# A change to a kernel

A Trainium2 kernel in Tile for eight cores. Each change is traced through the code before it is run; then its result is given, and at the end why.

## The inputs

From the reference program:

~~~python
kernel_name = 'mk_conv_preact_d2_conv_nchw128_fa776f'
_drawn_inputs = setup_float32
def setup_float32(seed: int = 0):
    np.random.seed(seed)
    _w = jnp.asarray
    def _rec_inputs():
        import jax
        import jax.numpy as jnp
        _gk = jax.random.key(0)
        x = -0.0003929 + 0.9999 * jax.random.normal(jax.random.fold_in(_gk, 1), (8, 128, 128, 128), jnp.float32)
        return x
    x = _rec_inputs()
    def _L0_conv_setup():
        import jax, jax.numpy as jnp
        import numpy as np
        HEADS = 4
        DIM_HEAD = 32
        DIM = 128
        HIDDEN = HEADS * DIM_HEAD
        key = jax.random.key(0)
        k1, k2, k3, k4 = jax.random.split(key, 4)
        B, C, H, W = (8, DIM, 128, 128)
        x = jax.random.normal(k1, (B, C, H, W), dtype=jnp.float32)
        w_qkv = jax.random.normal(k2, (3 * HIDDEN, DIM), dtype=jnp.float32) * (1.0 / np.sqrt(DIM))
        w_out = jax.random.normal(k3, (DIM, HIDDEN), dtype=jnp.float32) * (1.0 / np.sqrt(HIDDEN))
        b_out = jax.random.normal(k4, (DIM,), dtype=jnp.float32) * 0.01
        return {'x': x, 'w_qkv': w_qkv, 'w_out': w_out, 'b_out': b_out}
    _L0_conv_all = _L0_conv_setup()
    _L0_conv_in = {k: v for k, v in _L0_conv_all.items() if k in ('w_qkv', 'w_out', 'b_out', )}
    del _L0_conv_all
    def _L1_conv_setup():
        import jax, jax.numpy as jnp
        import numpy as np
        K = 3
        OUT = 128
        PAD = K // 2
        key = jax.random.key(0)
        k1, k2 = jax.random.split(key)
        x = jax.random.normal(k1, (32, 128, 56, 56), dtype=jnp.float32)
        weight = jax.random.normal(k2, (K * K * OUT, 128), dtype=jnp.float32) * 0.05
        return {'x': x, 'weight': weight}
    _L1_conv_all = _L1_conv_setup()
    _L1_conv_in = {k: v for k, v in _L1_conv_all.items() if k in ('weight', )}
    del _L1_conv_all
    return {
        "x": x,
        "L0_conv_w_qkv": _L0_conv_in["w_qkv"],
        "L0_conv_w_out": _L0_conv_in["w_out"],
        "L0_conv_b_out": _L0_conv_in["b_out"],
        "L1_conv_weight": _L1_conv_in["weight"],
    }
def setup_float32(seed=0):
    import zlib
    import numpy as np
    out = dict(_drawn_inputs(seed))
    spreads = {}
    factors = {'L0_conv_b_out': 6.295}
    for name, (base, spread) in spreads.items():
        noise = np.random.default_rng([zlib.crc32(name.encode()), seed]).standard_normal(out[name].shape)
        drawn = base * np.exp(spread * noise) if base else spread * noise
        out[name] = jnp.asarray(drawn.astype(out[name].dtype))
    for name, factor in factors.items():
        out[name] = (out[name] * factor).astype(out[name].dtype)
    return out
def setup_inputs():
    return {k: jnp.asarray(v).astype(jnp.bfloat16) for k, v in setup_float32(0).items()}
~~~

## The kernel

This version passes the check below.

~~~python
import numpy as np
import concourse.bass as bass
import concourse.tile as tile
from contextlib import ExitStack
from concourse import mybir
from concourse.libnrt import ArmIdentity
from concourse.kernels.custom_comms.operand import get_peer_info
F32 = mybir.dt.float32
BF = mybir.dt.bfloat16
I32 = mybir.dt.int32
ALU = mybir.AluOpType
ACTF = mybir.ActivationFunctionType
ENG = mybir.EngineType
G = 4
NR = G
R = 128 // G
PX = R * 128
CR = 8
NC = R // CR
CPX = CR * 128
NSLOT = 6
HW = 16384
def input_shard_spec():
    return {}
def _core_of_rank(arm, r):
    want = arm.logical - arm.logical % 8 + r
    base = int(arm) - int(arm) % 8
    for k in range(base, base + 8):
        a = ArmIdentity(k, n=128)
        if a.logical == want:
            return a
    raise AssertionError("no such core")
def kernel(tc, ins, outs):
    nc = tc.nc
    out = outs[0]
    x_in = ins["x"]
    wqkv, wout = ins["L0_conv_w_qkv"], ins["L0_conv_w_out"]
    bout, wconv = ins["L0_conv_b_out"], ins["L1_conv_weight"]
    eye = np.eye(128, dtype=np.float32)
    ga = np.kron(np.eye(32, dtype=np.float32), np.full((4, 4), 0.25, np.float32))
    msk = np.kron(np.eye(4, dtype=np.float32), np.ones((32, 32), np.float32))
    consts = nc.inline_tensor(np.concatenate([eye, ga, msk], 1), name="consts_k")
    import ml_dtypes
    eye_d = nc.inline_tensor(eye.astype(ml_dtypes.bfloat16), name="eye_k")
    edge = np.ones((8, 128, 4), np.float32)
    for r in range(8):
        edge[r, :, 0] = 0.0 if r % G == 0 else 1.0
        edge[r, :, 1] = 0.0 if r % G == G - 1 else 1.0
    edge[:, :, 2:4] = 1.0 - edge[:, :, 0:2]
    edges = nc.inline_tensor(edge, name="edges_k")
    pid = nc.partition_id()
    h = pid % G
    grp = pid // G
    es = ExitStack()
    with es:
        cst = es.enter_context(tc.sbuf_pool(name="cst", bufs=1))
        big = es.enter_context(tc.sbuf_pool(name="big", bufs=1))
        sm = es.enter_context(tc.sbuf_pool(name="sm", bufs=2))
        ps = es.enter_context(tc.psum_pool(name="ps", bufs=1))
        xs = []
        for k in range(NR):
            xk = big.tile([128, R + 2, 128], BF, name=f"x{k}")
            xs.append(xk)
        def load_x(k, parts):
            n = R // parts
            for j in range(parts):
                nc.sync.dma_start(out=xs[k][:, 1 + j * n:1 + (j + 1) * n, :],
                                  in_=x_in[bass.ds(grp * NR + k, 1), :, bass.ds(h * R + j * n, n), :].rearrange("b c h w -> c (b h) w"))
        def load_halo(k):
            for (row, dst) in (((h * R + 127) % 128, 0), ((h * R + R) % 128, R + 1)):
                nc.sync.dma_start(out=xs[k][:, dst, :],
                                  in_=x_in[bass.ds(grp * NR + k, 1), :, bass.ds(row, 1), :].rearrange("b c h w -> c (b h w)"))
        eyeb = cst.tile([128, 128], BF, name="eyeb")
        nc.scalar.dma_start(out=eyeb[:], in_=eye_d[:, :])
        load_x(0, 4)
        ct = cst.tile([128, 384], F32, name="ct")
        nc.scalar.dma_start(out=ct[:], in_=consts[:, :])
        wq_l = cst.tile([128, 3, 128], BF, name="wq_l")
        nc.scalar.dma_start(out=wq_l[:], in_=wqkv[:, :].rearrange("(t d) c -> d t c", t=3))
        load_x(1, 4)
        wo_l = cst.tile([128, 128], BF, name="wo_l")
        nc.scalar.dma_start(out=wo_l[:], in_=wout[:, :])
        bo = cst.tile([128, 1], BF, name="bo")
        nc.scalar.dma_start(out=bo[:], in_=bout[:].rearrange("(c o) -> c o", o=1))
        ed = cst.tile([128, 4], F32, name="ed")
        nc.sync.dma_start(out=ed[:], in_=edges[bass.ds(pid, 1), :, :].rearrange("a p f -> p (a f)"))
        load_halo(0)
        wc_l = cst.tile([128, 9, 128], BF, name="wc_l")
        def load_rest():
            nc.vector.memset(wc_l[:, 0, 0:1], 0.0)
            nc.vector.memset(xs[2][:, 1, 0:1], 0.0)
            nc.sync.dma_start(out=wc_l[:], in_=wconv[:, :].rearrange("(t o) i -> o t i", t=9))
            load_x(2, 4)
            load_halo(1)
            load_x(3, 4)
            load_halo(2)
            load_halo(3)
        eyef, gaf, mskf = ct[:, 0:128], ct[:, 128:256], ct[:, 256:384]
        onesf = cst.tile([128, 128], F32, name="onesf")
        nc.vector.memset(onesf[:], 1.0)
        xTs = []
        for i in range(2):
            xt = big.tile([128, R, 130], BF, name=f"xT{i}")
            nc.vector.memset(xt[:, :, 128:130], 1.0)
            xTs.append(xt)
        xTs = [xTs[k % 2] for k in range(NR)]
        wkT = cst.tile([128, 128], BF, name="wkT")
        wvT = cst.tile([128, 128], BF, name="wvT")
        woT = cst.tile([128, 128], BF, name="woT")
        wcT = cst.tile([128, 9, 128], BF, name="wcT")
        ws = cst.tile([128, 9, 128], BF, name="ws")
        bof = cst.tile([128, 1], F32, name="bof")
        ex1 = [big.tile([128, G, 130], F32, name=f"exa{k}") for k in range(NR)]
        ex2 = [big.tile([128, G, 130], F32, name=f"exb{k}") for k in range(NR)]
        land = [big.tile([128, 7, CPX], BF, name=f"land{s}") for s in range(NSLOT)]
        def weights_early():
            wt_ps = ps.tile([128, 8, 128], BF, name="wt_ps", tag="wk", bufs=3)
            nc.tensor.transpose(wt_ps[:, 0], wq_l[:, 1], eyeb[:])
            nc.vector.tensor_copy(out=wkT[:], in_=wt_ps[:, 0])
        def weights_mid():
            wt_ps = ps.tile([128, 8, 128], BF, name="wt_ps2", tag="wk", bufs=3)
            nc.tensor.transpose(wt_ps[:, 1], wq_l[:, 2], eyeb[:])
            nc.tensor.transpose(wt_ps[:, 2], wo_l[:], eyeb[:])
            nc.vector.tensor_copy(out=wvT[:], in_=wt_ps[:, 1])
            nc.vector.tensor_copy(out=woT[:], in_=wt_ps[:, 2])
            nc.vector.tensor_copy(out=bof[:], in_=bo[:])
        def weights_late(q):
            ctp = ps.tile([128, 8, 128], BF, name="ctp", tag="wk", bufs=3)
            for t in range(3):
                nc.tensor.transpose(ctp[:, t], wc_l[:, q * 3 + t], eyeb[:])
            nc.scalar.copy(out=wcT[:, q * 3:(q + 1) * 3], in_=ctp[:, 0:3])
        def weights_sums():
            wr = cst.tile([128, 3, 3, 128], F32, name="wr")
            wv4 = wcT[:].rearrange("p (a b) o -> p a b o", a=3)
            for (ry, a0, a1) in ((0, 1, 2), (1, 0, 1), (2, 0, 1)):
                nc.gpsimd.tensor_add(out=wr[:, ry], in0=wv4[:, a0], in1=wv4[:, a1])
                if ry == 1:
                    nc.gpsimd.tensor_add(out=wr[:, ry], in0=wr[:, ry], in1=wv4[:, 2])
            ws4 = ws[:].rearrange("p (a b) o -> p a b o", a=3)
            wtmp = cst.tile([128, 3, 128], F32, name="wtmp")
            nc.gpsimd.tensor_add(out=ws4[:, :, 0], in0=wr[:, :, 1], in1=wr[:, :, 2])
            nc.gpsimd.tensor_add(out=wtmp[:], in0=wr[:, :, 0], in1=wr[:, :, 1])
            nc.gpsimd.tensor_copy(out=ws4[:, :, 2], in_=wtmp[:])
            nc.gpsimd.tensor_add(out=ws4[:, :, 1], in0=wtmp[:], in1=wr[:, :, 2])
        st = [dict() for _ in range(NR)]
        def rsqrt16(v, tag):
            y = sm.tile([128, 1], F32, name="y0" + tag)
            nc.vector.tensor_scalar(out=y[:].bitcast(I32), in0=v[:].bitcast(I32), scalar1=-0.5, scalar2=float(0x5f3759df),
                                    op0=ALU.mult, op1=ALU.add)
            for i, c in enumerate((-3.0, -12.0)):
                u = sm.tile([128, 1], F32, name=f"u{i}" + tag)
                nc.vector.scalar_tensor_tensor(out=u[:], in0=y[:], scalar=v[:], in1=y[:], op0=ALU.mult, op1=ALU.mult)
                w = sm.tile([128, 1], F32, name=f"w{i}" + tag)
                nc.vector.scalar_tensor_tensor(out=w[:], in0=u[:], scalar=c, in1=y[:], op0=ALU.add, op1=ALU.mult)
                y = w
            return y
        def stage1(k):
            s = st[k]
            x, xT = xs[k], xTs[k]
            ng = R // 8
            tps = {}
            def t_(g, half):
                if half == 0:
                    tps[g] = ps.tile([128, 8, 128], BF, name="tp", tag="wk", bufs=3)
                for b in range(half * 4, half * 4 + 4):
                    nc.tensor.transpose(tps[g][:, b], x[:, 1 + g * 8 + b, :], eyeb[:])
                if half == 1:
                    if g % 2 == 1:
                        nc.scalar.copy(out=xT[:, g * 8:(g + 1) * 8, 0:128], in_=tps[g][:])
                    else:
                        nc.vector.tensor_copy(out=xT[:, g * 8:(g + 1) * 8, 0:128], in_=tps[g][:])
            def m_(g, half):
                if g == 0 and half == 0:
                    s["gram"] = ps.tile([128, 512], F32, name="gram", tag="acc", bufs=2)
                for b in range(half * 4, half * 4 + 4):
                    blk = g * 8 + b
                    nc.tensor.matmul(s["gram"][:, 0:129], lhsT=xT[:, blk, 0:128], rhs=xT[:, blk, 0:129],
                                     start=(blk == 0), stop=(blk == R - 1))
                if g == ng - 1 and half == 1:
                    nc.vector.tensor_copy(out=ex1[k][:, 0, 0:129], in_=s["gram"][:, 0:129])
            order = [(t_, 0)]
            for g in range(1, ng):
                order += [(t_, g), (m_, g - 1)]
            order += [(m_, ng - 1)]
            return [(lambda f=f, g=g, hf=hf: f(g, hf)) for f, g in order for hf in (0, 1)]
        def stats(k):
            s = st[k]
            def a_():
                gt = sm.tile([128, 129], F32, name="gt")
                nc.vector.tensor_reduce(out=gt[:], in_=ex1[k][:, :, 0:129].rearrange("p g f -> p f g"),
                                        axis=mybir.AxisListType.X, op=ALU.add)
                mE = sm.tile([128, 2], F32, name="mE")
                nc.vector.tensor_scalar(out=mE[:, 0:1], in0=gt[:, 128:129], scalar1=1.0 / HW, scalar2=None, op0=ALU.mult)
                junk = sm.tile([128, 128], F32, name="junk")
                nc.vector.tensor_tensor_reduce(out=junk[:], in0=gt[:, 0:128], in1=eyef, scale=1.0 / HW, scalar=0.0,
                                               op0=ALU.mult, op1=ALU.add, accum_out=mE[:, 1:2])
                s.update(gt=gt, mE=mE)
            def b_():
                mE = s["mE"]
                g1p = ps.tile([128, 512], F32, name="g1p", tag="ms", bufs=1)
                nc.tensor.matmul(g1p[:, 0:2], lhsT=gaf, rhs=mE[:], start=True, stop=True)
                g1 = sm.tile([128, 2], F32, name="g1")
                nc.vector.tensor_copy(out=g1[:], in_=g1p[:, 0:2])
                gsq = sm.tile([128, 1], F32, name="gsq")
                nc.vector.tensor_mul(out=gsq[:], in0=g1[:, 0:1], in1=g1[:, 0:1])
                ve = sm.tile([128, 1], F32, name="ve")
                nc.vector.scalar_tensor_tensor(out=ve[:], in0=g1[:, 1:2], scalar=1e-5, in1=gsq[:], op0=ALU.add, op1=ALU.subtract)
                y = rsqrt16(ve, "a")
                wkTs = sm.tile([128, 128], BF, name="wkTs")
                nc.vector.tensor_scalar(out=wkTs[:], in0=wkT[:], scalar1=y[:], scalar2=0.0625, op0=ALU.mult, op1=ALU.mult)
                r1 = sm.tile([128, 1], F32, name="r1")
                nc.vector.tensor_scalar(out=r1[:], in0=y[:], scalar1=0.0625, scalar2=None, op0=ALU.mult)
                s.update(g1=g1, r1=r1, wkTs=wkTs)
            return [a_, b_]
        def stats_late(k):
            s = st[k]
            def a_():
                mE, g1, r1 = s["mE"], s["g1"], s["r1"]
                dg = sm.tile([128, 3, 128], F32, name="dg", bufs=1)
                nc.vector.tensor_scalar(out=dg[:, 0], in0=eyef, scalar1=mE[:, 0:1], scalar2=None, op0=ALU.mult)
                nc.vector.tensor_scalar(out=dg[:, 1], in0=eyef, scalar1=g1[:, 0:1], scalar2=None, op0=ALU.mult)
                nc.vector.tensor_scalar(out=dg[:, 2], in0=eyef, scalar1=r1[:], scalar2=None, op0=ALU.mult)
                s["dg"] = dg
            def b_():
                mE, g1, r1, gt, dg = s["mE"], s["g1"], s["r1"], s["gt"], s["dg"]
                bcp = ps.tile([128, 512], F32, name="bcp", tag="ms", bufs=1)
                nc.tensor.matmul(bcp[:, 0:384], lhsT=onesf[:], rhs=dg[:].rearrange("p a b -> p (a b)"), start=True, stop=True)
                g1bc = sm.tile([128, 128], F32, name="g1bc")
                nc.scalar.copy(out=g1bc[:], in_=bcp[:, 128:256])
                wqs = sm.tile([128, 128], BF, name="wqs")
                nc.vector.tensor_tensor(out=wqs[:], in0=wq_l[:, 0], in1=bcp[:, 256:384], op=ALU.mult)
                covx = sm.tile([128, 130], F32, name="covx")
                junk2 = sm.tile([128, 128], F32, name="junk2")
                nc.vector.tensor_scalar(out=junk2[:], in0=bcp[:, 0:128], scalar1=mE[:, 0:1], scalar2=None, op0=ALU.mult)
                nc.vector.scalar_tensor_tensor(out=covx[:, 0:128], in0=gt[:, 0:128], scalar=1.0 / HW, in1=junk2[:],
                                               op0=ALU.mult, op1=ALU.subtract)
                nc.vector.tensor_sub(out=covx[:, 128:129], in0=mE[:, 0:1], in1=g1[:, 0:1])
                nc.vector.tensor_copy(out=covx[:, 129:130], in_=g1[:, 0:1])
                gb = sm.tile([128, 1], F32, name="gb")
                nc.vector.tensor_add(out=gb[:], in0=g1[:, 0:1], in1=bof[:])
                s.update(g1bc=g1bc, wqs=wqs, covx=covx, gb=gb)
            return [a_, b_]
        def stage2(k):
            s = st[k]
            x, xT = xs[k], xTs[k]
            ng = R // 4
            eTs = {}
            def k_(g):
                wkTs = s["wkTs"]
                kp = ps.tile([128, 4, 128], F32, name="kp", tag="wk", bufs=3)
                for b in range(4):
                    nc.tensor.matmul(kp[:, b], lhsT=x[:, 1 + g * 4 + b, :], rhs=wkTs[:], start=True, stop=True)
                eTs[g] = big.tile([128, 4, 128], BF, name="eT", bufs=4)
                nc.scalar.activation(out=eTs[g][:], in_=kp[:], func=ACTF.Exp)
            def a_(g):
                if g == 0:
                    s["pacc"] = ps.tile([128, 512], F32, name="pacc", tag="acc", bufs=2)
                for b in range(4):
                    blk = g * 4 + b
                    nc.tensor.matmul(s["pacc"][:, 0:129], lhsT=eTs[g][:, b], rhs=xT[:, blk, 0:129],
                                     start=(blk == 0), stop=(blk == R - 1))
                if g == ng - 1:
                    nc.vector.tensor_copy(out=ex2[k][:, 0, 0:129], in_=s["pacc"][:, 0:129])
            order = [(k_, 0), (k_, 1)]
            for g in range(2, ng):
                order += [(k_, g), (a_, g - 2)]
            order += [(a_, ng - 2), (a_, ng - 1)]
            return [(lambda f=f, g=g: f(g)) for f, g in order]
        def chain(k):
            s = st[k]
            def mt(n, dt=F32):
                return ps.tile([128, n], dt, name="mp", tag="ms", bufs=1)
            def c0():
                P = sm.tile([128, 129], F32, name="P")
                nc.vector.tensor_reduce(out=P[:], in_=ex2[k][:, :, 0:129].rearrange("p g f -> p f g"),
                                        axis=mybir.AxisListType.X, op=ALU.add)
                rS = sm.tile([128, 1], F32, name="rS")
                nc.vector.reciprocal(out=rS[:], in_=P[:, 128:129])
                pn = sm.tile([128, 128], BF, name="pn")
                nc.vector.scalar_tensor_tensor(out=pn[:], in0=P[:, 0:128], scalar=rS[:], in1=s["g1bc"][:],
                                               op0=ALU.mult, op1=ALU.subtract)
                s["pn"] = pn
            def c1():
                pnTp = mt(128, BF)
                nc.tensor.transpose(pnTp[:], s["pn"][:], eyeb[:])
                pnT = sm.tile([128, 128], BF, name="pnT")
                nc.vector.tensor_scalar(out=pnT[:], in0=pnTp[:], scalar1=s["r1"][:], scalar2=None, op0=ALU.mult)
                s["pnT"] = pnT
            def c2():
                cxp = mt(128)
                nc.tensor.matmul(cxp[:], lhsT=s["pnT"][:], rhs=wvT[:], start=True, stop=True)
                cx = sm.tile([128, 128], BF, name="cx")
                nc.vector.tensor_tensor(out=cx[:], in0=cxp[:], in1=mskf, op=ALU.mult)
                s["cx"] = cx
            def c3():
                up = mt(128)
                nc.tensor.matmul(up[:], lhsT=s["cx"][:], rhs=s["wqs"][:], start=True, stop=True)
                u = sm.tile([128, 128], BF, name="u")
                nc.vector.tensor_copy(out=u[:], in_=up[:])
                s["u"] = u
            def c4():
                u = s["u"]
                mp = mt(256)
                nc.tensor.matmul(mp[:, 0:128], lhsT=u[:], rhs=woT[:], start=True, stop=True)
                nc.tensor.matmul(mp[:, 128:256], lhsT=woT[:], rhs=u[:], start=True, stop=True)
                aT = sm.tile([128, 128], F32, name="aT")
                nc.vector.tensor_add(out=aT[:], in0=mp[:, 0:128], in1=eyef)
                a = sm.tile([128, 128], F32, name="a")
                nc.vector.tensor_add(out=a[:], in0=mp[:, 128:256], in1=eyef)
                ab = sm.tile([128, 128], BF, name="ab")
                nc.scalar.copy(out=ab[:], in_=a[:])
                s.update(a=a, aT=aT, ab=ab)
            def c5():
                a, aT, covx, gb = s["a"], s["aT"], s["covx"], s["gb"]
                acp = mt(130)
                nc.tensor.matmul(acp[:], lhsT=aT[:], rhs=covx[:], start=True, stop=True)
                s2 = sm.tile([128, 2], F32, name="s2")
                vc = sm.tile([128, 1], F32, name="vc")
                junk3 = sm.tile([128, 128], F32, name="junk3")
                nc.vector.tensor_tensor_reduce(out=junk3[:], in0=acp[:, 0:128], in1=a[:], scale=1.0, scalar=0.0,
                                               op0=ALU.mult, op1=ALU.add, accum_out=vc[:])
                nc.vector.tensor_add(out=s2[:, 0:1], in0=acp[:, 128:129], in1=gb[:])
                nc.vector.scalar_tensor_tensor(out=s2[:, 1:2], in0=s2[:, 0:1], scalar=s2[:, 0:1], in1=vc[:],
                                               op0=ALU.mult, op1=ALU.add)
                bp = sm.tile([128, 1], F32, name="bp")
                nc.vector.tensor_sub(out=bp[:], in0=gb[:], in1=acp[:, 129:130])
                s.update(s2=s2, bp=bp)
            def c6():
                bp = s["bp"]
                g2p = mt(2)
                nc.tensor.matmul(g2p[:], lhsT=gaf, rhs=s["s2"][:], start=True, stop=True)
                g2 = sm.tile([128, 2], F32, name="g2")
                nc.vector.tensor_copy(out=g2[:], in_=g2p[:])
                gsq = sm.tile([128, 1], F32, name="gsq2")
                nc.vector.tensor_mul(out=gsq[:], in0=g2[:, 0:1], in1=g2[:, 0:1])
                ve = sm.tile([128, 1], F32, name="ve2")
                nc.vector.scalar_tensor_tensor(out=ve[:], in0=g2[:, 1:2], scalar=1e-5, in1=gsq[:], op0=ALU.add, op1=ALU.subtract)
                y = rsqrt16(ve, "b")
                ar = sm.tile([128, 128], BF, name="ar")
                nc.vector.tensor_scalar(out=ar[:], in0=s["a"][:], scalar1=y[:], scalar2=0.0625, op0=ALU.mult, op1=ALU.mult)
                r2 = sm.tile([128, 1], F32, name="r2")
                nc.vector.tensor_scalar(out=r2[:], in0=y[:], scalar1=0.0625, scalar2=None, op0=ALU.mult)
                beta = sm.tile([128, 1], BF, name="beta")
                nc.vector.scalar_tensor_tensor(out=beta[:], in0=bp[:], scalar=g2[:, 0:1], in1=r2[:], op0=ALU.subtract, op1=ALU.mult)
                s.update(ar=ar, beta=beta)
                s["wp"] = sm.tile([128, 9, 128], BF, name="wp")
            wcf = wcT[:].rearrange("p t o -> p (t o)")
            def c7(q):
                ar, wp = s["ar"], s["wp"]
                wpf = wp[:].rearrange("p t o -> p (t o)")
                wpp = ps.tile([128, 384], F32, name="wpp", tag="wk", bufs=3)
                if q != 1:
                    nc.tensor.matmul(wpp[:], lhsT=ar[:], rhs=wcf[:, q * 384:(q + 1) * 384], start=True, stop=True)
                    nc.vector.tensor_copy(out=wpf[:, q * 384:(q + 1) * 384], in_=wpp[:])
                else:
                    for t in range(3):
                        nc.tensor.matmul(wpp[:, t * 128:(t + 1) * 128], lhsT=ar[:],
                                         rhs=wcf[:, 384 + t * 128:512 + t * 128], start=True, stop=(t != 1))
                        if t == 1:
                            nc.tensor.matmul(wpp[:, 128:256], lhsT=s["ab"][:], rhs=eyeb[:], start=False, stop=True)
                    nc.scalar.copy(out=wpf[:, q * 384:(q + 1) * 384], in_=wpp[:])
            def c8():
                bp, beta = s["bp"], s["beta"]
                b9p = mt(9)
                for t in range(9):
                    nc.tensor.matmul(b9p[:, t:t + 1], lhsT=ws[:, t], rhs=beta[:], start=True, stop=True)
                b9 = sm.tile([128, 3, 3], F32, name="b9")
                nc.vector.tensor_scalar(out=b9[:], in0=b9p[:].rearrange("p (a b) -> p a b", a=3), scalar1=bp[:],
                                        scalar2=None, op0=ALU.add)
                bd = sm.tile([128, 3, 3], F32, name="bd")
                for (ry, col) in ((0, 2), (2, 3)):
                    nc.vector.tensor_sub(out=bd[:, ry], in0=b9[:, ry], in1=b9[:, 1])
                    nc.vector.scalar_tensor_tensor(out=bd[:, ry], in0=bd[:, ry], scalar=ed[:, col:col + 1], in1=b9[:, 1],
                                                   op0=ALU.mult, op1=ALU.add)
                nc.vector.tensor_copy(out=bd[:, 1], in_=b9[:, 1])
                rb = sm.tile([128, 3, 128], F32, name="rb")
                nc.scalar.copy(out=rb[:, :, 1:127], in_=bd[:, :, 1:2].to_broadcast([128, 3, 126]))
                nc.scalar.copy(out=rb[:, :, 0:1], in_=bd[:, :, 0:1])
                nc.scalar.copy(out=rb[:, :, 127:128], in_=bd[:, :, 2:3])
                s["rb"] = rb
            def halo():
                nc.vector.tensor_scalar(out=xs[k][:, 0, :], in0=xs[k][:, 0, :], scalar1=ed[:, 0:1], scalar2=None, op0=ALU.mult)
                nc.vector.tensor_scalar(out=xs[k][:, R + 1, :], in0=xs[k][:, R + 1, :], scalar1=ed[:, 1:2], scalar2=None, op0=ALU.mult)
            def first():
                halo()
                c0()
            return [first, c1, c2, c3, c4, c5, c6, lambda: c7(1), lambda: c7(0), lambda: c7(2), c8]
        ys = {}
        taps = [(0, 0)] + [(dy, dx) for dy in (-1, 0, 1) for dx in (-1, 0, 1) if (dy, dx) != (0, 0)]
        def conv(k, c):
            s = st[k]
            x = xs[k]
            units = []
            for t in range(CR // 4):
                def u_(i, t=t):
                    r0 = c * CR + t * 4
                    if i == 0:
                        if t == 0:
                            ys[k, c] = big.tile([128, CPX], BF, name="y", bufs=4)
                        s["cp"] = ps.tile([128, 4, 128], F32, name="cp", tag="cv", bufs=2)
                    cp, wp, rb = s["cp"], s["wp"], s["rb"]
                    dy, dx = taps[i]
                    ca, cb = max(0, -dx), min(128, 128 - dx)
                    nc.tensor.matmul(cp[:, :, ca:cb], lhsT=wp[:, (dy + 1) * 3 + dx + 1],
                                     rhs=x[:, 1 + r0 + dy:5 + r0 + dy, ca + dx:cb + dx],
                                     start=(i == 0), stop=(i == 8))
                    if i == 8:
                        y3 = ys[k, c][:].rearrange("p (h w) -> p h w", w=128)
                        segs = [(0, 4, 1)]
                        if r0 == 0:
                            segs = [(0, 1, 0), (1, 4, 1)]
                        elif r0 == R - 4:
                            segs = [(0, 3, 1), (3, 4, 2)]
                        for (a0, a1, ry) in segs:
                            nc.vector.tensor_tensor(out=y3[:, t * 4 + a0:t * 4 + a1, :], in0=cp[:, a0:a1, :],
                                                    in1=rb[:, ry:ry + 1, :].to_broadcast([128, a1 - a0, 128]), op=ALU.add)
                units += [(lambda i=i, u_=u_: u_(i)) for i in range(9)]
            return units
        def run(units):
            for u in units:
                u()
        def merge(prim, sec):
            done = 0
            for i, u in enumerate(prim):
                u()
                while done < len(sec) and done * len(prim) < (i + 1) * len(sec):
                    sec[done]()
                    done += 1
            run(sec[done:])
        def send_ex(cc, ex, k, sem):
            for arm in tc.SwitchCoreId([ENG.Pool], n=128):
                rank = arm.logical % 8
                for j in range(1, G):
                    peer = get_peer_info(arm.pa, _core_of_rank(arm, rank ^ j).pa)
                    cc.remote_dma(ex[k][:, j, 0:129], ex[k][:, 0, 0:129], remote_sem=cc.sems[sem],
                                  pid=peer.peer_pid, routing_id=peer.peer_routing_id, dma_engine_mask=peer.peer_dma_mask)
            n = 16 * (min(G, 4) - 1) + (32 if G == 8 else 0)
            cc.wait_inc(cc.sems[sem], n, acquire=[ex[k][:, 1:G, :]])
        def step_no(k, c):
            return k * NC + c
        def out_rows(img, hh, c):
            r0 = hh * R + c * CR
            return out[img, :, r0:r0 + CR, :].rearrange("c h w -> c (h w)")
        relay = {0: (1,), 1: (2, 3, 4), 4: (5, 6, 7)}
        def send_y(cc, k, c):
            s = step_no(k, c)
            slot = s % NSLOT
            y = ys[k, c]
            for arm in tc.SwitchCoreId([ENG.Pool, ENG.SP], n=128):
                rank = arm.logical % 8
                def to(r):
                    return get_peer_info(arm.pa, _core_of_rank(arm, r).pa)
                if s >= NSLOT:
                    if rank != 0:
                        cc.wait_inc(cc.sems[CRED + slot], 8 if rank == 4 else 16, block_collective=True)
                    for r in relay.get(rank, ()):
                        peer = to(r)
                        cc.remote_sem_update(cc.sems[CRED + slot], pid=peer.peer_pid, routing_id=peer.peer_routing_id,
                                             dma_engine_mask=peer.peer_dma_mask,
                                             release=[land[slot][:, :, :]] if rank == 0 else [])
                if rank != 0:
                    peer = to(0)
                    cc.remote_dma(land[slot][:, rank - 1, :], y[:], remote_sem=cc.sems[OUT + slot],
                                  pid=peer.peer_pid, routing_id=peer.peer_routing_id, dma_engine_mask=peer.peer_dma_mask)
                else:
                    nc.sync.dma_start(out=out_rows(k, 0, c), in_=y[:])
                    cc.wait_inc(cc.sems[OUT + slot], 3 * 16 + 4 * 8, acquire=[land[slot][:, :, :]])
                    for r in range(1, 8):
                        nc.sync.dma_start(out=out_rows((r // G) * NR + k, r % G, c), in_=land[slot][:, r - 1, :])
        E1, E2 = 0, NR
        OUT = 2 * NR
        CRED = OUT + NSLOT
        allbuf = [e[:, :, :] for e in ex1 + ex2 + land]
        with tc.collective(replica_groups=[list(range(8))], shared_outs=allbuf, sems=CRED + NSLOT) as cc:
            with tc.manual_schedule(engines={ENG.PE, ENG.Activation, ENG.DVE}):
                run(stage1(0))
                send_ex(cc, ex1, 0, E1)
                weights_early()
                run(stage1(1))
                send_ex(cc, ex1, 1, E1 + 1)
                weights_mid()
                run(stats(0))
                load_rest()
                run(stage2(0))
                send_ex(cc, ex2, 0, E2)
                run(stats_late(0))
                run(stats(1))
                run(stage2(1))
                send_ex(cc, ex2, 1, E2 + 1)
                for q in range(3):
                    weights_late(q)
                weights_sums()
                merge(stage1(2), chain(0))
                send_ex(cc, ex1, 2, E1 + 2)
                run(stats_late(1))
                for k in range(NR):
                    for c in range(NC):
                        sec = []
                        if c == 0 and k >= 1 and k + 1 < NR:
                            sec = stage2(k + 1)
                        if c == 0 and k == 0 and NR > 3:
                            sec = stage1(3)
                        if c == 3 and k + 1 < NR:
                            sec = chain(k + 1)
                        if c == 1 and k + 2 < NR:
                            sec = sec + stats(k + 2)
                        if c == 2 and k + 2 < NR:
                            sec = sec + stats_late(k + 2)
                        merge(conv(k, c), sec)
                        send_y(cc, k, c)
                        if c == 0 and k >= 1 and k + 1 < NR:
                            send_ex(cc, ex2, k + 1, E2 + k + 1)
                        if c == 0 and k == 0 and NR > 3:
                            send_ex(cc, ex1, 3, E1 + 3)
~~~

## The check

Each version is built for the chip and then run in the instruction-level simulator with its race detector on. The run must end, and the outputs must be finite and agree with the reference within bounds. A version can fail by a data race, a semaphore race, a deadlock, NaN or inf, wrong values, a read of memory that it has not written, or a refusal by the build. The simulator fills memory that was never written with NaN and refuses most reads of bytes that still belong to an earlier tile. Tile gives a tile its slot at its first write; tiles of one tag take their slots in the order in which the code first writes them, while other ready work may be reordered; a deadlock over slots is found when the kernel is built. The race detector takes semaphore waits and drains, with what follows from them, as order. Queue order serves between TensorE's matmuls and transposes, except in the row-tile case below; on another engine it does not order a compute instruction's write after an earlier compute instruction's read, whatever the distance. It also counts as data races, when nothing orders them, two engines on one PSUM bank and 32-partition quadrant, reads included; two matmuls from different row tiles of one tiling mode into one bank and quadrant; and two Pool instructions in which different Q7 cores both read or both write the same 16 partitions, the cores being counted from each operand's start partition. A wait on an engine's compute instruction covers its earlier compute instructions. Most reads of SBUF or PSUM bytes last written under another tensor's name are refused, padding included.

## Change 1, to the kernel above

~~~diff
--- before.py
+++ after.py
@@ -86,13 +86,12 @@
         nc.sync.dma_start(out=ed[:], in_=edges[bass.ds(pid, 1), :, :].rearrange("a p f -> p (a f)"))
         load_halo(0)
         wc_l = cst.tile([128, 9, 128], BF, name="wc_l")
+        nc.scalar.dma_start(out=wc_l[:], in_=wconv[:, :].rearrange("(t o) i -> o t i", t=9))
+        load_x(2, 4)
         def load_rest():
-            nc.vector.memset(wc_l[:, 0, 0:1], 0.0)
-            nc.vector.memset(xs[2][:, 1, 0:1], 0.0)
-            nc.sync.dma_start(out=wc_l[:], in_=wconv[:, :].rearrange("(t o) i -> o t i", t=9))
-            load_x(2, 4)
+            nc.vector.memset(xs[3][:, 1, 0:1], 0.0)
+            load_x(3, 4)
             load_halo(1)
-            load_x(3, 4)
             load_halo(2)
             load_halo(3)
         eyef, gaf, mskf = ct[:, 0:128], ct[:, 128:256], ct[:, 256:384]
@@ -154,7 +153,7 @@
                 nc.vector.scalar_tensor_tensor(out=w[:], in0=u[:], scalar=c, in1=y[:], op0=ALU.add, op1=ALU.mult)
                 y = w
             return y
-        def stage1(k):
+        def stage1(k, on_act=(1, 3)):
             s = st[k]
             x, xT = xs[k], xTs[k]
             ng = R // 8
@@ -165,7 +164,7 @@
                 for b in range(half * 4, half * 4 + 4):
                     nc.tensor.transpose(tps[g][:, b], x[:, 1 + g * 8 + b, :], eyeb[:])
                 if half == 1:
-                    if g % 2 == 1:
+                    if g in on_act:
                         nc.scalar.copy(out=xT[:, g * 8:(g + 1) * 8, 0:128], in_=tps[g][:])
                     else:
                         nc.vector.tensor_copy(out=xT[:, g * 8:(g + 1) * 8, 0:128], in_=tps[g][:])
@@ -419,14 +418,15 @@
         def run(units):
             for u in units:
                 u()
-        def merge(prim, sec):
-            done = 0
+        def weave(prim, at):
             for i, u in enumerate(prim):
+                run(at.get(i, ()))
                 u()
-                while done < len(sec) and done * len(prim) < (i + 1) * len(sec):
-                    sec[done]()
-                    done += 1
-            run(sec[done:])
+            for i in sorted(at):
+                if i >= len(prim):
+                    run(at[i])
+        def spread(sec, first, step):
+            return {first + step * i: [u] for i, u in enumerate(sec)}
         def send_ex(cc, ex, k, sem):
             for arm in tc.SwitchCoreId([ENG.Pool], n=128):
                 rank = arm.logical % 8
@@ -475,40 +475,42 @@
             with tc.manual_schedule(engines={ENG.PE, ENG.Activation, ENG.DVE}):
                 run(stage1(0))
                 send_ex(cc, ex1, 0, E1)
-                weights_early()
-                run(stage1(1))
+                sa, sb = stats(0)
+                weave(stage1(1, on_act=(1, 2, 3)), {1: [weights_early], 4: [sa], 9: [sb]})
                 send_ex(cc, ex1, 1, E1 + 1)
-                weights_mid()
-                run(stats(0))
-                load_rest()
-                run(stage2(0))
+                la, lb = stats_late(0)
+                sa, sb = stats(1)
+                weave(stage2(0), {1: [load_rest, la], 4: [lb], 7: [weights_mid], 9: [sa], 13: [sb]})
                 send_ex(cc, ex2, 0, E2)
-                run(stats_late(0))
-                run(stats(1))
-                run(stage2(1))
+                ch = chain(0)
+                weave(stage1(2, on_act=(1, 2, 3)), {2: ch[0:1], 4: [lambda: weights_late(1)], 7: [lambda: weights_late(0)],
+                                                    9: [lambda: weights_late(2), weights_sums],
+                                                    11: ch[1:2], 14: ch[2:3]})
+                send_ex(cc, ex1, 2, E1 + 2)
+                weave(stage2(1), {1: ch[3:4], 4: ch[4:5], 8: ch[5:6], 12: ch[6:7]})
                 send_ex(cc, ex2, 1, E2 + 1)
-                for q in range(3):
-                    weights_late(q)
-                weights_sums()
-                merge(stage1(2), chain(0))
-                send_ex(cc, ex1, 2, E1 + 2)
-                run(stats_late(1))
+                run(ch[7:])
                 for k in range(NR):
+                    ch = chain(k + 1) if k + 1 < NR else []
                     for c in range(NC):
-                        sec = []
-                        if c == 0 and k >= 1 and k + 1 < NR:
-                            sec = stage2(k + 1)
-                        if c == 0 and k == 0 and NR > 3:
-                            sec = stage1(3)
-                        if c == 3 and k + 1 < NR:
-                            sec = chain(k + 1)
-                        if c == 1 and k + 2 < NR:
-                            sec = sec + stats(k + 2)
-                        if c == 2 and k + 2 < NR:
-                            sec = sec + stats_late(k + 2)
-                        merge(conv(k, c), sec)
+                        at = {}
+                        if c == 0 and k + 1 < NR:
+                            at = spread(stage2(k + 1) if k else stage1(3), 1, 1)
+                        if c == 1:
+                            if k + 1 < NR:
+                                la, lb = stats_late(k + 1)
+                                at = {1: [la], 4: [lb]}
+                            if k + 2 < NR:
+                                sa, sb = stats(k + 2)
+                                at.update({6: [sa], 11: [sb]})
+                        if c == 2 and ch:
+                            at = {0: ch[0:1], 8: ch[1:2], 11: ch[2:3], 14: ch[3:4], 17: ch[4:5]}
+                        if c == 3 and ch:
+                            at = {3: ch[5:6], 7: ch[6:7], 15: ch[7:8], 16: ch[8:9], 17: ch[9:]}
+                        weave(conv(k, c), at)
                         send_y(cc, k, c)
-                        if c == 0 and k >= 1 and k + 1 < NR:
-                            send_ex(cc, ex2, k + 1, E2 + k + 1)
-                        if c == 0 and k == 0 and NR > 3:
-                            send_ex(cc, ex1, 3, E1 + 3)
+                        if c == 0 and k + 1 < NR:
+                            if k:
+                                send_ex(cc, ex2, k + 1, E2 + k + 1)
+                            else:
+                                send_ex(cc, ex1, 3, E1 + 3)
~~~

### Trace

1. The hunks in order.
- Setup: the `wc_l` DMA moves to the scalar queue and becomes unconditional. `load_x(2, 4)` moves there too. `load_rest` keeps a memset of `xs[3]`, `load_x(3, 4)` and three halo loads.
- `stage1` gains `on_act`, which chooses the engine that evacuates `tp` (tag `wk`).
- `merge` becomes `weave`, plus `spread`.
- Prologue: `weights_early`, `weights_mid`, `weights_late`, `stats`, `stats_late` and `chain(0)` move inside `stage1`/`stage2` units. They touch tags `wk` and `ms`, the `sm` tiles, and `wkT`, `wvT`, `woT`, `bof`, `wcT`.
- Main loop: fixed insertion points for `stats_late(k+1)`, `stats(k+2)` and `chain(k+1)`. `stage2(1)` now follows `stage1(2)`.

2. Early loads. Does removing the two memsets leave `wc_l` or `xs[2]` unwritten? `nc.scalar.dma_start(out=wc_l[:], ...)` covers all nine taps. `load_x(2, 4)` writes rows 1 to 32 in four pieces of eight, and halo rows 0 and 33 come from `load_halo(2)` in `load_rest`. The source layouts are those of the earlier calls and SP or ACT may issue a plain copy. The memset of `xs[3][:, 1, 0:1]` precedes `load_x(3, 4)`, which overwrites it; Tile tracks that write after write.

3. `on_act`. `R` = 32, so `ng` = 4 and g is 0 to 3. The default `(1, 3)` equals `g % 2 == 1`. With `(1, 2, 3)`, g = 2 moves to the scalar engine: a bf16 PSUM read into SBUF, the same operands as its neighbours. That is legal.

4. `weave` indices. It runs `at[i]` before `prim[i]`. `stage1` has 16 units: t0 (0,1), t1 (2,3), m0 (4,5), t2 (6,7), m1 (8,9), t3 (10,11), m2 (12,13), m3 (14,15). `stage2` also has 16: k0, k1, then k2, a0, k3, a1 and so on, then a6, a7. `conv` has 2 × 9 = 18 units, 0 to 17. The largest insertion index is 17 in `conv` and 14 in `stage1`, so nothing is dropped.

5. Tag `wk` with three slots. Could a half-filled `tp` plus an inserted tile exhaust them? In `stage1(1)`, index 1 puts `wt_ps` between the halves of t0: `tp` holds one slot and `wt_ps` a second, and its copy to `wkT` depends only on its own transpose. In `stage1(2)`, `weights_late(0)` at 7 falls between the halves of t2; again one `tp` is held open while `ctp` comes and goes. In `conv`, the inserted `stage1(3)` uses `wk` while `cp` uses `cv`. No cycle appears.

6. `stage1(1)` insertions. `sa` at 4 reads `ex1[0]`, whose slots 1 to 3 are received under `send_ex(cc, ex1, 0, E1)`'s `cc.wait_inc(..., 48, acquire=...)`, emitted earlier. `sb` at 9 reads `wkT`, written by `weights_early` at 1, and `gaf` from `ct`. Producers come first here.

7. `stage2(0)` insertions: `{1: [load_rest, la], 4: [lb], 7: [weights_mid], 9: [sa], 13: [sb]}`. `la` reads `mE`, `g1`, `r1` from `stats(0)` and writes `dg`, all ready. `lb` is `stats_late(0)`'s `b_`. It reads `dg`, `gt`, `wq_l`, and at its end:
`nc.vector.tensor_add(out=gb[:], in0=g1[:, 0:1], in1=bof[:])`.
Who writes `bof` before index 4? A search of the printed code gives the allocation `bof = cst.tile([128, 1], F32, name="bof")`, which writes nothing, and one write, `nc.vector.tensor_copy(out=bof[:], in_=bo[:])`, the last line of `weights_mid`. The DMA fills `bo`, a different tile in bf16.

8. Can the order be otherwise? `weave` calls `lb` before unit 4 and `weights_mid` before unit 7, so the read is emitted first. Both are Vector instructions inside `tc.manual_schedule(engines={ENG.PE, ENG.Activation, ENG.DVE})`, which keeps DVE in code order. Tracking follows code order too: the later copy is a write after this read, so no dependency can pull it forward. Before the change, `weights_mid()` ran ahead of `run(stats(0))` and thus ahead of `stats_late(0)`. On every core the `tensor_add` therefore reads 128 × 4 bytes of `bof` that nothing has written; the tile does not even have a slot from a first write.

9. Consequence if the read went through: NaN in `gb`, then `s2[:, 0:1]` in `c5`, `bp`, `g2`, `ve2`, `ar`, and every output of image 0. The unwritten read itself comes first. It is also unconditional.

10. Does the same gap affect `wvT` and `woT`? They are read in `c2` (index 14 of `stage1(2)`) and `c4` (index 4 of `stage2(1)`), both after index 7 of `stage2(0)`. Those producers are in time. For k = 1 and later, `bof` has been written too.

11. Chain(0). `first` at 2 of `stage1(2)` follows `send_ex(cc, ex2, 0, E2)`; its `g1bc` comes from `lb`. `wcT` is filled at 4, 7 and 9, before `run(ch[7:])`, and `ws` by `weights_sums` at 9 before `c8`. `weights_sums` uses Pool on SBUF tiles only.

12. Two-buffer `sm` tiles. `stats(2)` in conv(0, 1) takes the slots of `stats(0)`: `r1` was last read by chain(0)'s `c1` and `wkTs` by `stage2(0)`, both earlier. `stats_late(1)` precedes `stats(2)` in that conv (1, 4 against 6, 11). In conv(1, 1) `stats(3)` takes `stats(1)`'s slots; chain(1)'s `c1` ran in conv(0, 2). `rb` and `wp` of k+1 replace those of k−1, finished.

13. `xTs`. `stage1(2)` overwrites `xTs[0]` after `stage2(0)`. `stage2(1)` reads `xTs[1]` before `stage1(3)` in conv(0, 0) rewrites it. The exchange sequence is the same on every core, with its own semaphore per exchange.

14. Forecast. The loads, slots and exchanges close; the one finding is `bof[:]` read by `lb` at index 4 while its only writer sits in `weights_mid` at index 7. It is certain on every schedule, and precedes the NaN it would spread, so the first failure expected is a read of never-written memory.

Verdict before the run: it reads memory that it has not written, or goes out of bounds (chance of passing: 3 in 100).

### Result

The version read memory that it had not written, or went out of bounds.

~~~text
concourse.bass_interp.WorkerFailure: Worker process crashed during simulation: 1 (exit code 1), 2 (exit code 1), 3 (exit code 1), 4 (exit code 1), 5 (exit code 1), 6 (exit code 1), 7 (exit code 1), 8 (exit code 1)
Worker 1 raised RuntimeError: Attempt to read data for sbuf tensor bof_156 (id: 25) accessed memory that's uninitialized
(The other workers' errors are in this exception's `raised`, and on stderr.)
~~~

## Trying a fix

Steps 7 and 8 found this fault: `bof_156` in the message of Worker 1 is the tile `bof`, read by `lb` at index 4 ahead of `weights_mid` at index 7. The repair can write it earlier; `weights_early` does so and leaves every new insertion point alone.

~~~diff
--- before.py
+++ after.py
@@ -117,4 +117,5 @@
             nc.tensor.transpose(wt_ps[:, 0], wq_l[:, 1], eyeb[:])
             nc.vector.tensor_copy(out=wkT[:], in_=wt_ps[:, 0])
+            nc.vector.tensor_copy(out=bof[:], in_=bo[:])
         def weights_mid():
             wt_ps = ps.tile([128, 8, 128], BF, name="wt_ps2", tag="wk", bufs=3)
@@ -123,5 +124,4 @@
             nc.vector.tensor_copy(out=wvT[:], in_=wt_ps[:, 1])
             nc.vector.tensor_copy(out=woT[:], in_=wt_ps[:, 2])
-            nc.vector.tensor_copy(out=bof[:], in_=bo[:])
         def weights_late(q):
             ctp = ps.tile([128, 8, 128], BF, name="ctp", tag="wk", bufs=3)
~~~

`weights_early` runs at index 1 of `stage1(1)`, before all of `stage2(0)`, so `bof` is written once before `lb` reads it. `bo` is loaded during setup and Tile waits for that DMA. No tile, slot or semaphore count is added. `wvT` and `woT` still precede `c2` and `c4`. The remaining risk is a fault in the new interleaving that the early stop hid; the tags `wk` and `ms` and the two-buffer tiles show none. Chance of passing: 90 in 100.

The patched version passed the check.

The run confirms that `bof` is written before `lb` reads it and that the kept insertions pass the check; the patched version was not run on a chip. The patch cures the fault and gives up no part of the change. The Vector engine, kept in code order, now meets the copy's wait for `bo` already in `stage1(1)`. Index 1 of `stage2(0)`, ahead of `lb`, would also have served.

## Why change 1 failed

The deciding rule, that never-written memory may as a rule not be read, comes from the message and the check; the order comes from the code. In the passing kernel, `weights_mid()` stood before `run(stats(0))`, hence before `run(stats_late(0))`.

A chip would be harmed too (not run): the code leaves the bias out of `gb` for `k` = 0, image 0 of each group of four cores, and adds whatever those bytes hold, which then reaches `s2`, `bp`, `ar` and `rb`.

The trace in hindsight. Steps 7 and 8 decided it. Step 1 has false words. "becomes unconditional": `load_rest()` was already called unconditionally. "moves there too", said after the scalar queue: `load_x` still issues `nc.sync.dma_start`. "keeps a memset of `xs[3]`": before, the memset was on `xs[2]`; the one on `xs[3]` is new. "`chain(0)` move inside": `merge(stage1(2), chain(0))` already ran it among the units of `stage1(2)`, and its last four units now run outside, in `run(ch[7:])`. None touches the finding. Step 8's remark on a missing slot is not settled; the message shows only a read of uninitialized memory. The recounted unit counts (16, 16, 18), the count 48 and the insertion indices hold. The patched version keeps the insertions, so it settles the slot and order doubts of steps 5, 6 and 10 to 13 for the check.

To carry over. When helper calls are re-placed at numbered points of a unit list, list every tile each helper writes, including a small cast at its end, and compare the writer's index with the first reader's.
